# A change to a kernel

A Trainium2 kernel in raw Bass. Each change is traced through the code before it is run; then its result is given, and at the end why.

## The inputs

The reference program's inputs, by name, type and shape:

~~~text
x: float32 [6250, 128]
src: int32 [106250]
dst: int32 [106250]
edge_attr_128: float32 [106250, 128]
edge_weight: float32 [106250]
L0_gnn_W1: float32 [3, 128, 128]
L0_gnn_b1: float32 [3, 128]
L0_gnn_g1: float32 [3, 128]
L0_gnn_be1: float32 [3, 128]
L0_gnn_W2: float32 [3, 128, 128]
L0_gnn_b2: float32 [3, 128]
L0_gnn_gbn: float32 [2, 128]
L0_gnn_bbn: float32 [2, 128]
L1_gnn_W1: float32 [128, 128]
L1_gnn_b1: float32 [128]
L1_gnn_W2: float32 [128, 128]
L1_gnn_b2: float32 [128]
L2_gnn_W_l: float32 [128, 128]
L2_gnn_b_l: float32 [128]
L2_gnn_W_r: float32 [128, 128]
L2_gnn_gamma: float32 [128]
L2_gnn_beta: float32 [128]
L3_gnn_W_pool: float32 [128, 128]
L3_gnn_b_pool: float32 [128]
L3_gnn_W1_self: float32 [128, 128]
L3_gnn_W1_neigh: float32 [128, 128]
L3_gnn_b1: float32 [128]
L3_gnn_W2_self: float32 [128, 128]
L3_gnn_W2_neigh: float32 [128, 128]
L3_gnn_b2: float32 [128]
~~~

## The kernel

This version passes the check below. Parts that the changes do not touch are left out, as marked.

~~~python
import numpy as np
from contextlib import ExitStack
import concourse.bass as bass
from concourse import mybir
N = 6250
E = 106250
D = 128
GT = 8
G = 2 * -(-E // (2 * 128 * GT))
T = G * GT
EP = T * 128
GE = GT * 128
W = 128
NR = N + 150
BLK = 625
NBLK = N // BLK
TN = 125
TPB = BLK // TN
BIG = 3.0e38
CHUNK = -(-N // (G // 2))
CPIECE = 1 << 22
CROW = 32000
CJ = 640
SUBJ = 5
NSUB = 10
NPAN = 4
HALF = 375
TW = SUBJ * BLK
NTURN = 4
KEYW = 8192.0
SPARE_GAP = 32
LAG_FIRST, LAG_FALL, LAG_LEAST = 18.0, 3.0, 2.0
KRW = GE + 256
NEAR = 255
KRS = GE - 128 + NEAR
NWP = 2
DONE_AT = tuple(11 + 21 * (c // 2) + 11 * (c % 2) for c in range(NBLK - 1)) + (G,)
PART_AT = {DONE_AT[c] + 2 + d: c * NBLK + d for c in range(NBLK - 1) for d in range(NBLK)}
ZPARTS = 5
# ... lines 40 to 46 stand in the diff
LANE = -(-HL // 3)
SHARES_FROM = 6
SHARES_TURN = SHARES_FROM + HL // GT
FAR = 1000.0
BN_EPS = 1e-5
NORM_EPS = 1e-12
def build_program(nc, a, out):
    F32, I32, BF16 = mybir.dt.float32, mybir.dt.int32, mybir.dt.bfloat16
    ALU, ACT, AX = mybir.AluOpType, mybir.ActivationFunctionType, mybir.AxisListType
    ctx = ExitStack()
    with ctx:
        def sb(name, shape, dt=F32):
            return ctx.enter_context(nc.sbuf_tensor(name, shape, dt))
        def sem(name):
            return ctx.enter_context(nc.semaphore(name))
        table = nc.dram_tensor("table", [NR, D], F32).ap()
        start_penalty = nc.dram_tensor("start_penalty", [G, GE], F32).ap()
        key_rows = nc.dram_tensor("key_rows", [G, KRW], F32).ap()
        counts = nc.dram_tensor("counts", [NBLK + 1, CPIECE], BF16).ap()
        turned = nc.dram_tensor("turned", [NBLK, 128, NBLK * TW], BF16).ap()
        shares = nc.dram_tensor("shares", [NBLK + 1, CPIECE], F32).ap()
        shares_flat = shares.rearrange("c (e o) -> (c e) o", o=1)
        blank = nc.dram_tensor("blank", [128, 6400], F32).ap()
        degree_rows = nc.dram_tensor("degree_rows", [2, N], F32).ap()
        counts_flat = counts.rearrange("c (e o) -> (c e) o", o=1)
        F32R = mybir.dt.float32r
        def sb_with(name, shape, also, dt=F32R):
            at = -(-nc.sbuf_base // 32) * 32
            tile = sb(name, *shape)
            return tile, nc.alloc_sbuf_tensor_at(also, [128, tile.shape[1] * 4 // 4], dt, offset=at)
        X, CX = sb_with("X", ([128, N],), "CX")
        HH, XH = sb_with("HH", ([128, 6400],), "XH")
        AA = sb("AA", [128, 6400])
        BB, CB = sb_with("BB", ([128, 6400],), "CB")
        H, A, B = HH[:, 0:N + W], AA[:, 0:N + W], BB[:, 0:N]
        DEG, XL = sb_with("DEG", ([128, 6400],), "XL")
        WS = H
        PAN = sb("PAN", [128, 6400])
        gbuf = [PAN[:, b * GT * D:(b + 1) * GT * D].rearrange("p (k f) -> p k f", k=GT) for b in range(2)]
        sel = [PAN[:, (2 + b) * GT * W:(3 + b) * GT * W].rearrange("p (k f) -> p k f", k=GT) for b in range(2)]
        panel = [PAN[:, :].bitcast(BF16)[:, u * SUBJ * CJ:(u + 1) * SUBJ * CJ].rearrange("p (j d) -> p j d", j=SUBJ)
                 for u in range(NPAN)]
        turned_panel = [w.rearrange("p j d -> p (j d)")[:, 0:TW] for w in panel]
        turned_tile = [w.rearrange("p (j d) -> p j d", j=SUBJ) for w in turned_panel]
        stage = [X[:, :].bitcast(BF16)[:, u * TW:(u + 1) * TW].rearrange("p (t k n) -> p t k n", t=TPB, n=TN)
                 for u in range(NTURN)]
        XP2F, CP = sb_with("XP2", ([128, 3200],), "CP")
        XP2 = XP2F[:, :].bitcast(BF16)
        xpart = [HH[:, 0:3200].bitcast(BF16).rearrange("p (j f) -> p j f", f=D),
                 HH[:, 3200:6400].bitcast(BF16).rearrange("p (j f) -> p j f", f=D),
                 XP2.rearrange("p (j f) -> p j f", f=D)]
        halves = [w[:, :].rearrange("p (j f) -> p j f", f=D) for w in (XH, XL)]
        SSB = sb("SSB", [128, 2 * BLK])
        SS = [SSB[:, b * BLK:(b + 1) * BLK] for b in range(2)]
        ST = [sb(f"ST{b}", [128, TPB, D]) for b in range(2)]
        src_i = sb("src_i", [128, T + 2 * GT], I32)
        dst_f = sb("dst_f", [128, T])
        src_f = sb("src_f", [128, T + 2 * GT])
        flag_i = sb("flag_i", [1, 1], I32)
        keyloc = sb("keyloc", [128, T + GT])
        ew = sb("ew", [128, T + GT])
        is_end = sb("is_end", [128, T], BF16)
        idx_slot = [sb(f"idx_slot{b}", [128, GT], I32) for b in range(2)]
        col_slot = [sb(f"col_slot{b}", [128, GT]) for b in range(2)]
        ident = sb("ident", [128, 128])
        iota = sb("iota", [128, W])
        ones = sb("ones", [128, 128])
        base_i = sb("base_i", [1, G], I32)
        zneed_i = sb("zneed_i", [1, G], I32)
        ident_h = sb("ident_h", [128, 128], BF16)
        ident_r = sb("ident_r", [128, 128], F32R)
        ones_h = sb("ones_h", [128, 128], BF16)
        spare = sb("spare", [128, T])
        mask = spare[:, 0:NEAR]
        acc = [sb(f"acc{b}", [128, GT]) for b in range(2)]
        lo_f = sb("lo_f", [128, GT])
        hi_f = sb("hi_f", [128, GT])
        lo_i = sb("lo_i", [128, GT], I32)
        hi_i = sb("hi_i", [128, GT], I32)
        firsts = sb("firsts", [128, T], BF16)
# ... lines 127 to 187 left out
        near_w, near_k, same, before, behind = (BB[0:G, j * KRW:(j + 1) * KRW] for j in range(5))
# ... lines 189 to 257 left out
        panel_used = sem("panel_used")
# ... lines 259 to 276 left out
        cast_act = sem("cast_act")
        cast_dve = sem("cast_dve")
# ... lines 279 to 386 left out
        def cast_done(v):
            m, s = divmod(v, NSUB)
            if s in ON_DVE:
                return cast_dve, m * len(ON_DVE) + ON_DVE.index(s) + 1
            return cast_act, m * (NSUB - len(ON_DVE)) + s - sum(d < s for d in ON_DVE) + 1
# ... lines 392 to 407 left out
        def act_casts(act, n, c, subs):
            for s in subs:
                if s in ON_DVE:
# ... lines 411 to 419 left out
                last.then_inc(cast_act, 1)
        def dve_casts(dve, n, c, subs):
            for s in subs:
                if s not in ON_DVE:
# ... lines 424 to 430 left out
        def sp_cast_panels(sp, n):
            for u in range(NBLK * NSUB):
# ... lines 433 to 436 left out
                elif last // (NBLK * NSUB) == 1 and last % NSUB in ON_DVE:
                    sp.wait_ge(panel_summed, cast_done(last)[1] - len(ON_DVE) * NBLK)
                else:
                    sp.wait_ge(*cast_done(last))
# ... lines 441 to 505 left out
        def pe_dense(pe, n, lin, terms, ready, taken=None, scales=False, own=True, between=None):
# ... lines 507 to 515 left out
            for c in range(NBLK):
# ... lines 517 to 521 left out
                for s in range(NSUB):
# ... lines 523 to 529 left out
                    pe.wait_ge(*cast_done(v))
# ... lines 531 to 936 left out
                    one_group(i, b)
                    dve_share_columns(dve, 1, i * (2 * GT) + (b - SHARES_TURN) * GT, GT)
            for b in range(2):
                dve.wait_ge(counted[b], 16 * GT * (G // 2))
                dve.sem_inc(built, 1)
            dve_share_places(dve)
            for k, q in enumerate(range((G - SHARES_TURN) * GT, HL, GT)):
                dve_share_columns(dve, 1, q, GT).then_inc(half_chain, 1)
                dve.wait_ge(half_chain, 2 * 7 + k + 1)
            dve.sem_inc(share_ready, 1)
            for c in range(NBLK):
                dve_stats_chunk(dve, 0, c, A)
        def dve_unit_weights(dve):
            def step(n, ins):
                ins.then_inc(unit_chain, 1)
                dve.wait_ge(unit_chain, n)
            dve.wait_ge(near_in, 32)
            nc.vector.memset(same[:, 0:1], 0.0)
            step(1, nc.vector.tensor_tensor(out=same[:, 1:KRW], in0=near_i[:, 1:KRW], in1=near_i[:, 0:KRW - 1],
                                            op=ALU.is_equal))
            nc.vector.tensor_tensor_scan(before[:, 0:128 + GE], same[:, 0:128 + GE], near_w[:, 0:128 + GE],
                                         zero_c[0:G, :], ALU.mult, ALU.add)
            nc.vector.tensor_tensor_scan(behind[:, KRW - 2:127:-1], same[:, KRW - 1:128:-1],
                                         near_w[:, KRW - 2:127:-1], zero_c[0:G, :], ALU.mult, ALU.add
                                         ).then_inc(unit_chain, 1)
        def dve_unit_weights_rest(dve):
            def step(n, ins):
                ins.then_inc(unit_chain, 1)
                dve.wait_ge(unit_chain, n)
            inner = slice(128, 128 + GE)
            dve.wait_ge(unit_chain, 2)
            step(3, nc.vector.tensor_tensor(out=before[:, inner], in0=before[:, inner], in1=behind[:, inner], op=ALU.add))
            step(4, nc.vector.tensor_tensor(out=before[:, inner], in0=before[:, inner], in1=near_w[:, inner],
                                            op=ALU.subtract))
            step(5, nc.vector.tensor_scalar(before[:, inner], before[:, inner], NORM_EPS, None, ALU.max))
            step(6, nc.vector.reciprocal(before[:, inner], before[:, inner]))
            nc.vector.tensor_tensor(out=unit_w, in0=near_w[:, inner], in1=before[:, inner], op=ALU.mult
                                    ).then_inc(unit_rows, 1)
        def dve_keep_units(dve):
            dve.wait_ge(unit_full, 1)
            for h in range(2):
                last = nc.vector.tensor_copy(ew[:, 0:T].rearrange("p (g k) -> p k g", k=GT)[:, 4 * h:4 * h + 4, :],
                                             unit_ps[h])
            last.then_inc(unit_kept, 1)
        def pe_units(pe):
            pe.wait_ge(unit_rows, 1)
            for k in range(GT):
                last = nc.tensor.transpose(unit_ps[k // 4][:, k % 4, :], unit_w[:, k * 128:(k + 1) * 128], ident[0:G, 0:G])
            last.then_inc(unit_full, 1)
        def dve_in_degrees(dve):
            dve.wait_ge(turn_taken, NBLK * NSUB * TPB + 4)
            nc.vector.tensor_reduce(out=rin[0:TN, :], in_=in_sums.rearrange("p c j -> p j c"), axis=AX.X, op=ALU.add)
            dve.drain()
            nc.vector.tensor_scalar(rin[0:TN, :], rin[0:TN, :], 1.0, None, ALU.max)
            dve.drain()
            nc.vector.reciprocal(rin[0:TN, :], rin[0:TN, :]).then_inc(rin_ready, 1)
        def dve_between_second(dve):
            for c in range(1, NBLK):
                dve_casts(dve, 1, c, range(0, 4))
                if c == 1:
                    dve_unit_weights(dve)
                if c == 2:
                    dve_unit_weights_rest(dve)
                if c == NBLK // 2:
                    dve_split_biases(dve)
                dve_casts(dve, 1, c, range(4, NSUB))
                dve_stats_chunk(dve, 2, c - 1, A)
            dve_stats_chunk(dve, 2, NBLK - 1, A)
        def dve_split_biases(dve):
            dve.wait_ge(bias_in, 16)
            nc.vector.tensor_copy(bias_parts[0], bias_raw).then_inc(bias_split, 1)
            dve.wait_ge(bias_split, 1)
            nc.vector.tensor_tensor(out=bias_raw, in0=bias_raw, in1=bias_parts[0], op=ALU.subtract).then_inc(bias_split, 1)
            dve.wait_ge(bias_split, 2)
            nc.vector.tensor_copy(bias_parts[1], bias_raw).then_inc(bias_split, 1)
            dve.wait_ge(bias_split, 3)
            nc.vector.tensor_tensor(out=bias_parts[2], in0=bias_raw, in1=bias_parts[1], op=ALU.subtract
                                    ).then_inc(bias_split, 1)
        def dve_row_sums(dve):
            for c in range(1, NBLK):
                dve_casts(dve, 2, c, range(0, NSUB))
                dve_stats_chunk(dve, 4, c - 1, A)
            dve.wait_ge(panel_summed, len(ON_DVE) * NBLK)
            dve.wait_ge(*cast_done(2 * NBLK * NSUB - 1))
            nc.vector.tensor_reduce(out=rdeg[0:TN, :], in_=sums_rest.rearrange("p c j -> p j c"), axis=AX.X, op=ALU.add)
            dve.drain()
            nc.vector.tensor_tensor(out=rdeg[0:TN, :], in0=rdeg[0:TN, :], in1=sums_first, op=ALU.add)
            dve.drain()
            nc.vector.tensor_scalar(rdeg[0:TN, :], rdeg[0:TN, :], 1.0, None, ALU.max)
            dve.drain()
            nc.vector.reciprocal(rdeg[0:TN, :], rdeg[0:TN, :]).then_inc(rdeg_ready, 1)
            dve_stats_chunk(dve, 4, NBLK - 1, A)
        def dve_mean(dve):
            def mean(i, b):
                dve.wait_ge(panel_used, NPAN + NBLK * NSUB * 3 + i * (2 * NSUB) + (b + 1) * NSUB)
                for h, (lo, w) in enumerate(((0, HALF), (HALF, BLK - HALF))):
                    at = bass.ds(i * (2 * BLK) + (b * BLK + lo), w)
                    last = nc.vector.tensor_tensor(out=A[:, at], in0=A[:, at], in1=dense_ps[b][h], op=ALU.mult)
                last.then_inc(yT_kept, 1)
            for c in range(NBLK):
                if c + 1 < NBLK:
                    dve_casts(dve, 3, c + 1, range(0, 2))
                if c == 0:
                    dve.wait_ge(rdeg_spread, 16)
                mean(c // 2, c % 2)
                if c + 1 < NBLK:
                    dve_casts(dve, 3, c + 1, range(2, NSUB))
        def dve_in_mean(dve):
            for c in range(NBLK):
                if c + 1 < NBLK:
                    dve_casts(dve, 4, c + 1, range(0, 2))
                if c == 0:
                    dve.wait_ge(rin_spread, 16)
                dve.wait_ge(panel_used, NPAN + NBLK * NSUB * 4 + (c + 1) * NSUB)
                degree_mean(dve, c)
                if c + 1 < NBLK:
                    dve_casts(dve, 4, c + 1, range(2, NSUB))
                    dve_stats_chunk(dve, 8, c, A)
            dve_stats_chunk(dve, 8, NBLK - 1, A)
        def degree_mean(dve, c):
            for h, (lo, w) in enumerate(((0, HALF), (HALF, BLK - HALF))):
                at = slice(c * BLK + lo, c * BLK + lo + w)
                last = nc.vector.tensor_tensor(out=A[:, at], in0=A[:, at], in1=dense_ps[c % 2][h], op=ALU.mult)
            last.then_inc(lin_src, 1)
        def add_bias(to, which):
            for p in range(3):
                last = nc.tensor.matmul(to, ones_h[0:1, 0:TN], bias_parts[p][:, which * D:(which + 1) * D],
                                        start=False, stop=(p == 2))
            return last
        def y_tile(c, t):
            return row_ps[c % 2][0:TN, t * 128:(t + 1) * 128]
        def node_cols(c, t):
            return slice((c * TPB + t) * TN, (c * TPB + t + 1) * TN)
        def chunk_cols(c):
            return slice(c * BLK, (c + 1) * BLK)
        def pe_chunk_linear(pe, lin, c, w, src, ps, own=None):
            pe.wait_ge(lin_taken, NBLK * lin + c + 2)
            for lo, hi in ((0, 512), (512, BLK)):
                last = nc.tensor.matmul(ps[:, lo:hi], wt[w], src[:, c * BLK + lo:c * BLK + hi],
                                        start=True, stop=own is None)
            if own is not None:
                for part in range(2):
                    for t in range(TPB):
                        at, first = own_columns(t * TN)
                        end = min(at + TN + 1, 512)
                        rows = halves[part][0:TN, own * TPB + t, :]
                        last = nc.tensor.matmul(wide_ps[1][0][:, at:end], rows, ident_r[0:TN, first:first + end - at],
                                                start=False, stop=(part == 1 and t == TPB - 1))
                    nc.tensor.matmul(wide_ps[1][1][:, 0:BLK - 513], rows,
                                     ident_r[0:TN, first + end - at:first + TN - 1], start=False, stop=False)
                    last = nc.tensor.matmul(wide_ps[1][1][:, BLK - 513:BLK - 512], rows.bitcast(F32),
                                            ident[0:TN, TN - 1:TN], start=False, stop=part == 1)
            last.then_inc(lin_full, 1)
        def pe_turn_rows(pe, c):
            for t in range(TPB):
                last = nc.tensor.transpose(y_tile(c, t), A[:, node_cols(c, t)], ident[:, :])
            last.then_inc(y_made, 1)
        def pe_back(pe, s, c):
            pe.wait_ge(y_normed, NBLK * s + c + 1)
            pe.wait_ge(y_kept, NBLK * (s - 1) + c) if s > 1 or c else None
            for t in range(TPB):
                last = nc.tensor.transpose(back_ps[1][:, t, :], ST[c % 2][0:TN, t, :], ident[0:TN, 0:TN])
            last.then_inc(y_back, 1)
        def unit_step(pe, k):
            if k < NBLK:
                pe.wait_ge(aff_done, 2 * NBLK + k + 1)
                pe_chunk_linear(pe, 5, k, "L0_W2_2", A, blk_ps[1])
# ... lines 1104 to 1771 left out
        def dve_rownorm(dve, k, r, term, after, twice=False, by_length=False, pieces=None):
# ... lines 1773 to 1879 left out
        def dve_times(dve, dst, other, op, tell, after=None):
# ... lines 1881 to 2372 left out
~~~

## The check

Each version is built for the chip and then run in the instruction-level simulator with its race detector on. The run must end, and the outputs must be finite and agree with the reference within bounds. A version can fail by a data race, a semaphore race, a deadlock, NaN or inf, wrong values, a read of memory that it has not written, or a refusal by the build. The simulator fills memory that was never written with NaN and refuses most reads of bytes that still belong to an earlier tile.

## Change 1, to the kernel above

~~~diff
--- before.py
+++ after.py
@@ -40,7 +40,7 @@
 ZBUILT = 7
 ZEROS_AT = {"dense1": (1,) * 10, "taken1": 5, "dense2": (0,) * 10}
 NCAST = 3
-ON_DVE = (1, 3, 6, 8)
+ON_DVE = (1, 3, 5, 7, 9)
 HALO = 63
 HL = T // 2
 HWIDE = HL + 2 * HALO
~~~

### Trace

1. The single hunk changes `ON_DVE = (1, 3, 6, 8)` to `(1, 3, 5, 7, 9)`. Subpanels 5, 7 and 9 of each chunk go to VectorE, while 6 and 8 go to ScalarE. It touches `cast_act`, `cast_dve`, `panel_summed`, the four `panel` slots, the load slots of `sp_cast_panels`, and the totals using `len(ON_DVE)`. No shape in the printed lines follows it.

2. Do the cast counts follow? `cast_done` gives, for v=5 (m=0, s=5), `cast_dve` 0·5+2+1=3. For v=9 it is 5, for v=11 it is 1·5+0+1=6, and for v=199 (m=19, s=9) it is 19·5+4+1=100. On ScalarE, s=0,2,4,6,8 give `s - sum(d < s ...) + 1` = 1,2,3,4,5, and v=10 gives 1·5+1=6. Each count is dense and increasing. `act_casts` skips on `if s in ON_DVE` and `dve_casts` on `if s not in ON_DVE`, so each s is cast once wherever both callers cover 0..9.

3. Do the printed callers cover the new indices? `dve_between_second` calls `range(0, 4)` and `range(4, NSUB)`: 1,3, then 5,7,9. `dve_mean` and `dve_in_mean` use `range(0, 2)` and `range(2, NSUB)`: 1, then 3,5,7,9. `dve_row_sums` uses the whole range. All are ascending, so no index is lost across a cut. The c=0 calls and the n=0 pass are left out.

4. Does SP's slot reuse match? For pass n=1 and s in `ON_DVE`, it waits `cast_done(last)[1] - len(ON_DVE) * NBLK`. At v=101, m=10 gives 51-50=1; at v=155, m=15 gives 78-50=28; at v=199 it is 50. The final `dve.wait_ge(panel_summed, len(ON_DVE) * NBLK)` also asks for 50. One sum per VectorE cast meets these; the increment itself is left out.

5. The line `dve.wait_ge(*cast_done(2 * NBLK * NSUB - 1))` changes meaning. Formerly s=9 belonged to ScalarE, so it asked `cast_act` for 19·6+5+1=120. Now it asks `cast_dve` for 100, VectorE's own counter. It no longer directly proves that ScalarE's last n=1 casts are complete, the last being v=198 with `cast_act` 100. The following `tensor_reduce` over `sums_rest` may read sums that ScalarE wrote. Is another order present?

6. Before that reduce, VectorE runs `dve_casts(dve, 2, c, range(0, NSUB))` for c=1..9. The final cast there is v=299, reusing the panel slot of v=295 if slots are taken modulo `NPAN`=4. PE reaches that v only after `pe.wait_ge(*cast_done(v))` on every earlier v, including v=198 on `cast_act`. The mean code's `panel_used` target, `NPAN + NBLK * NSUB * 3 + ...`, shows that count following PE's consumption. SP likewise waits `sp.wait_ge(*cast_done(last))` in u order, so a loaded n=2 panel already stands behind old ScalarE casts. The operand waits inside `dve_casts` are left out, but a cast of a loaded panel into a reused slot needs those paths. ScalarE's queue is strict FIFO by the Trainium skill's PSUM page, and `last.then_inc(cast_act, 1)` sits on the engine instruction, which that page says fires on completion. Thus the lost direct wait is covered transitively, about a hundred casts later.

7. Can VectorE at s=9 wait in a ring? Its slot predecessor is s=5, cast earlier by VectorE itself; s=7 follows s=3 and s=5 follows s=1. PE consumes in order. At c=1 the next VectorE work, `dve_stats_chunk(dve, 2, c - 1, A)`, now stands after s=9 instead of s=8. A ring would need PE to stop between s=5 and s=9 for those stats. PE's `between` hooks and their position are left out; nothing printed places such a wait there.

8. In `dve_mean`, mean(0) waits `panel_used` 4+300+10=314, that is, the end of chunk 0 of pass 3. VectorE has cast only s=1 of chunk 1 beforehand, exactly as under the old tuple, and 3,5,7,9 follow. At c=9 no casts remain. PE's chunk c does not need a VectorE cast placed after mean(c). This path is free of a cycle.

9. Is the operation legal on its new engine? The same casts already run on both engines for other s, with SBUF operands. The n=1 sums use the `panel_summed` path for any s in `ON_DVE`. If an unseen array had room for only four VectorE columns it would overflow, but no printed line sizes one so.

10. The counters, callers and totals scale with the tuple. The riskiest access is the `sums_rest` reduce after its `cast_act` wait vanished; PE's `pe.wait_ge(*cast_done(v))`, together with the n=2 casts, closes it. Remaining risk is a ring through hidden hooks or a literal in hidden cast code. The forecast is a pass.

Verdict before the run: it passes the check (chance of passing: 73 in 100).

### Result

The version failed with a data race.

~~~text
RaceCondition: Single-core race (core 0)
READ(SSB) without proper synchronization with prior op WRITE(SSB) which is Activation instruction #1197, but this READ is only synchronized with Activation instructions through #1196.
Prior Instruction I-11284 : ACT Activation wait:S[panel_used]>=300 out=[dt.float32r@CX_49_set:[[6250, 125], [1, 625]], dt.float32@SSB_set+440:[[1250, 125], [1, 1]]] in=[dt.bfloat16@PAN_set+6400:[[12800, 125], [1, 625]], 0, 1, 0] func=ActivationFunctionType.Copy 
Current Instruction I-17381 : DVE TensorReduce wait:S[cast_dve]>=100 out=[dt.float32@rdeg_set:[[50, 125], [1, 50]]] in=[dt.float32@SSB_set:[[1250, 125], [1, 50], [50, 9]]] op=AluOpType.add axis=AxisListType.X 
~~~

## Trying a fix

The ScalarE activation #1197 writes a row sum at SSB+440; the VectorE `tensor_reduce` reads nine rows of 50 there, with ScalarE known only through #1196. 440 is 8·50+40, so chunk 9, s=8. Step 5 names the lost wait, but step 6 wrongly covers it with a later pass. The `panel_used` wait of 300 fits v=198 if v starts at `dve_casts` n=1 (likely), so the casts just before the reduce end at v=199. The new `ON_DVE` makes `cast_done(199)` `cast_dve` 100, VectorE's own count, where it was `cast_act` 120. A repair must wait for all ScalarE casts of both passes: 2·10·(10-5)=100 on `cast_act`. `panel_summed` 50 remains for VectorE's sums. The other printed `cast_done` uses concern one panel each.

~~~diff
--- before.py
+++ after.py
@@ -1018,5 +1018,5 @@
                 dve_stats_chunk(dve, 4, c - 1, A)
             dve.wait_ge(panel_summed, len(ON_DVE) * NBLK)
-            dve.wait_ge(*cast_done(2 * NBLK * NSUB - 1))
+            dve.wait_ge(cast_act, 2 * NBLK * (NSUB - len(ON_DVE)))
             nc.vector.tensor_reduce(out=rdeg[0:TN, :], in_=sums_rest.rearrange("p c j -> p j c"), axis=AX.X, op=ALU.add)
             dve.drain()
~~~

`cast_act` reaches 100 with the last activation of v=198, and ScalarE's earlier sums precede it in the same queue, so the reduce stands after all of them. Later increments follow the counted ones. ScalarE's v=198 needs only panel use that does not depend on this reduce, so no ring appears. The dropped wait concerned VectorE's own casts, which `panel_summed` 50 should cover. A second fault in left-out cast code remains the main risk. Chance of passing: 85 in 100.

The patched version passed the check.

The pass confirms that waiting for `cast_act` at 100 closes the race; the patched version was not run on a chip. The patch cures the fault and keeps the whole new `ON_DVE`, with one direct wait restored. The numbering of v, which the try marks as likely, and the increments of `panel_summed` that must cover VectorE's own sums rest on left-out lines. The forecast's "needs only panel use" is too narrow: the activation reads PAN, so its panel must also be loaded. No other printed place needs mending.

## Why change 1 failed

The deciding rule is that of the Trainium skill's page "The Big Picture": engines run independently, and unsynchronised access to one memory is a real hazard. Before the change s=9 was ScalarE's, so the wait computed from the last cast named ScalarE's own final cast, which stood behind all its earlier sums. With s=9 on VectorE the same line names `cast_dve`, and nothing holds the reduce behind ScalarE's sums of v=198. A chip could therefore read a stale sum; that was not run.

The trace in hindsight. Step 5 found the lost wait and asked the right question; step 6 closed it wrongly. It took `dve_casts(dve, 2, ...)` as v=200 to 299, so that v=198 lay "about a hundred casts" back, and steps 4, 5 and 9 likewise called the summed pass n=1. The mapping from n to v was assumed.

Printed hints were there: the printed cast calls begin at n=1, and `dve_row_sums` casts n=2 and then, after one `dve_stats_chunk` call, waits for all of `panel_summed` and for `cast_done(2 * NBLK * NSUB - 1)`, its own last cast. Read so, VectorE's final cast, v=199, proves nothing about v=198: PE need not yet have used v=198.

FIFO order on ScalarE and an increment on completion, cited in step 6, do not order VectorE's read unless some wait carries that order to VectorE. Step 10 repeats the false closing. The counts in steps 2 and 8 recount correctly, and the ring asked about in step 7 did not appear in the run of the patched version.

To carry over. When a change moves work between engines, evaluate each wait computed from the last item: if it now names the reader's own semaphore, the other engine's final writes need a wait of their own, unless another chain of waits already orders them before the read. Fix the pass numbering before calling the lost wait covered.
